# A change to a kernel

A Trainium2 kernel in Tile for eight cores. Each change is traced through the code before it is run; then its result is given, and at the end why.

## The inputs

From the reference program:

~~~python
kernel_name = 'mk_seq_postln_d1_jaxref_r8_e687d2'
_drawn_inputs = setup_float32
def setup_float32(seed: int=0):
    np.random.seed(seed)
    _w = jnp.asarray
    def _L0_attn_setup():
        import jax, jax.numpy as jnp
        import numpy as np
        DIM = 128
        HEADS = 16
        HEAD_DIM = DIM // HEADS
        FEAT = 32
        B, N = (4, 512)
        def _elu1(x):
            return jnp.where(x > 0, x + 1.0, jnp.exp(x))
        key = jax.random.key(0)
        k_x, k_qkv, k_proj, k_wo, k_bo = jax.random.split(key, 5)
        x = jax.random.normal(k_x, (B, N, DIM), dtype=jnp.float32)
        w_qkv = jax.random.normal(k_qkv, (DIM, 3 * DIM), dtype=jnp.float32) * (1.0 / np.sqrt(DIM))
        proj_matrix = jax.random.normal(k_proj, (HEADS, HEAD_DIM, FEAT), dtype=jnp.float32) * (1.0 / np.sqrt(HEAD_DIM))
        w_out = jax.random.normal(k_wo, (DIM, DIM), dtype=jnp.float32) * (1.0 / np.sqrt(DIM))
        b_out = jax.random.normal(k_bo, (DIM,), dtype=jnp.float32) * 0.01
        return {'x': x, 'w_qkv': w_qkv, 'proj_matrix': proj_matrix, 'w_out': w_out, 'b_out': b_out}
    _L0_attn_in = _L0_attn_setup()
    def _L0_ffn_setup():
        import jax, jax.numpy as jnp
        import numpy as np
        B, S, H, F, E = (4, 256, 128, 512, 8)
        key = jax.random.key(0)
        ks = jax.random.split(key, 8)
        s = 1.0 / np.sqrt(H)
        sf = 1.0 / np.sqrt(F)
        return {'x': jax.random.normal(ks[0], (B, S, H), jnp.float32), 'wr': jax.random.uniform(ks[1], (H, E), jnp.float32, -s, s), 'br': jax.random.uniform(ks[2], (E,), jnp.float32, -s, s), 'w1': jax.random.uniform(ks[3], (E, H, F), jnp.float32, -s, s), 'b1': jax.random.uniform(ks[4], (E, F), jnp.float32, -s, s), 'w2': jax.random.uniform(ks[5], (E, F, H), jnp.float32, -sf, sf), 'b2': jax.random.uniform(ks[6], (E, H), jnp.float32, -sf, sf)}
    _L0_ffn_in = _L0_ffn_setup()
    _d = {'L0_attn_x': _L0_attn_in['x'], 'L0_attn_w_qkv': _L0_attn_in['w_qkv'], 'L0_attn_proj_matrix': _L0_attn_in['proj_matrix'], 'L0_attn_w_out': _L0_attn_in['w_out'], 'L0_attn_b_out': _L0_attn_in['b_out'], 'L0_ffn_wr': _L0_ffn_in['wr'], 'L0_ffn_br': _L0_ffn_in['br'], 'L0_ffn_w1': _L0_ffn_in['w1'], 'L0_ffn_b1': _L0_ffn_in['b1'], 'L0_ffn_w2': _L0_ffn_in['w2'], 'L0_ffn_b2': _L0_ffn_in['b2']}
    _x0 = _d['L0_attn_x']
    _d['L0_attn_x'] = jax.random.normal(jax.random.fold_in(jax.random.key(0), 1), (4, 1024, 128), dtype=_x0.dtype)
    del _x0
    return _d
def setup_float32(seed=0):
    import zlib
    import numpy as np
    out = dict(_drawn_inputs(seed))
    spreads = {}
    factors = {'L0_ffn_b1': 3.144}
    for name, (base, spread) in spreads.items():
        noise = np.random.default_rng([zlib.crc32(name.encode()), seed]).standard_normal(out[name].shape)
        drawn = base * np.exp(spread * noise) if base else spread * noise
        out[name] = jnp.asarray(drawn.astype(out[name].dtype))
    for name, factor in factors.items():
        out[name] = (out[name] * factor).astype(out[name].dtype)
    return out
def setup_inputs():
    return {k: jnp.asarray(v).astype(jnp.bfloat16) for k, v in setup_float32(0).items()}
~~~

## The kernel

This version passes the check below.

~~~python
import ml_dtypes
import numpy as np
from concourse import bass, mybir
from concourse.libnrt import (
    TRN2_NUM_CORES_PER_NODE,
    PhysicalAddress,
    get_dma_mask_from_physical,
    logical_to_physical_core_id,
)
NODE = TRN2_NUM_CORES_PER_NODE
BF = mybir.dt.bfloat16
FH = mybir.dt.float16
F32 = mybir.dt.float32
ALU = mybir.AluOpType
ACTF = mybir.ActivationFunctionType
AX = mybir.AxisListType
E, CAP = 8, 64
OFF = 1024.0
def input_shard_spec():
    return {"L0_attn_x": (("core_a", "core_b"), "hbm", None)}
def _const_c():
    p = np.arange(128)
    m64 = (p[:, None] // 32 == (np.arange(64)[None, :] % 32) // 8).astype(np.float32)
    return m64.astype(ml_dtypes.bfloat16)
def _const_d():
    p = np.arange(128)
    tri = (p[:, None] < p[None, :]).astype(np.float32) - OFF * np.eye(128)
    e64 = (p[:, None] == 0) * np.tile(np.arange(8) * 64.0, 2)[None, :]
    ind4 = np.zeros((128, 512))
    ind4[0:4] = np.kron(np.eye(4), np.ones((1, 128)))
    return np.concatenate([tri, e64, ind4], 1).astype(ml_dtypes.bfloat16)
def _const_fh():
    iota = np.tile(np.arange(512) - OFF, (128, 1))
    return np.concatenate([iota, np.eye(128)], 1).astype(np.float16)
def _const_f32():
    p = np.arange(128)
    return (np.arange(8)[None, :] * 64.0 + (p % 64)[:, None] - OFF).astype(np.float32)
def kernel(tc, ins, outs):
    nc = tc.nc
    out = outs[0]
    x = ins["L0_attn_x"]
    cc_d = nc.inline_tensor(_const_c(), name="ccd")
    cd_d = nc.inline_tensor(_const_d(), name="cdd")
    cfh_d = nc.inline_tensor(_const_fh(), name="cfhd")
    cf32_d = nc.inline_tensor(_const_f32(), name="cf32d")
    V, S, G, T = nc.vector, nc.scalar, nc.gpsimd, nc.tensor
    PE, ACT, DVE = mybir.EngineType.PE, mybir.EngineType.Activation, mybir.EngineType.DVE
    POOL = mybir.EngineType.Pool
    with tc.sbuf_pool(name="sb", bufs=1) as sb, tc.psum_pool(name="ps", bufs=1) as ps:
        def st(shape, dt, name):
            return sb.tile(shape, dt, name=name)
        def bank(b, shape, name, dt=F32):
            return ps.tile(shape, dt, name=name, tag=f"B{b}", bufs=1)
        kvp = st([128, 4, 64], BF, "kvp")
        kvrx = st([128, 4, 64], BF, "kvrx")
        mine = [st([128, 2, 128], BF, f"mine{g}") for g in range(2)]
        every = [st([128, 8, 2, 128], BF, f"every{g}") for g in range(2)]
        with tc.collective(
            replica_groups=[list(range(8))], shared_outs=[kvrx[:], every[0][:], every[1][:]], sems=3
        ) as cc, tc.manual_schedule(engines={PE, ACT, DVE, POOL}):
            s_kv, *s_out = cc.sems
            x_sb = st([128, 4, 128], BF, "x_sb")
            wqkv = st([128, 384], BF, "wqkv")
            proj = st([128, 32], BF, "proj")
            m64 = st([128, 64], BF, "m64")
            hmask = st([128, 16], BF, "hmask")
            iwr = st([128, 136], BF, "iwr")
            cd = st([128, 656], BF, "cd")
            cen = st([128, 128], BF, "cen")
            cfh = st([128, 640], FH, "cfh")
            pcol = st([128, 8], F32, "pcol")
            wo = st([128, 128], BF, "wo")
            brow = st([128, 2, 136], BF, "brow")
            bcol = st([128, 1], BF, "bcol")
            br_sb = st([128, 8], BF, "br_sb")
            w1 = st([128, 8, 512], BF, "w1")
            w2 = st([128, 8, 4, 128], BF, "w2")
            b1 = st([128, 8, 128], BF, "b1")
            b2b = st([128, 8, 128], BF, "b2b")
            b1cb = st([128, 4], BF, "b1cb")
            b1c = st([128, 4], F32, "b1c")
            ones = st([128, 128], BF, "ones")
            one0 = st([128, 128], BF, "one0")
            m1 = st([128, 1], F32, "m1")
            eps8 = st([128, 1], F32, "eps8")
            vaug = st([128, 4, 4, 64], BF, "vaug")
            zer = st([128, 128], BF, "zer")
            ident = iwr[:, 8:136]
            wr = st([128, 8], BF, "wr")
            wrl = st([128, 8], BF, "wrl")
            nc.sync.dma_start(out=x_sb[:], in_=x.rearrange("b (p i) d -> p (b i) d", p=128))
            nc.scalar.dma_start(out=wqkv[:], in_=ins["L0_attn_w_qkv"][:, :])
            nc.sync.dma_start(out=proj[:], in_=ins["L0_attn_proj_matrix"].rearrange("h d f -> (h d) f"))
            nc.scalar.dma_start(out=m64[:], in_=cc_d[:, :])
            S.preload_act_table_set("natural_log_exp_and_others")
            V.memset(one0[:], 0.0)
            V.memset(one0[0:1, :], 1.0)
            V.memset(ones[:], 1.0)
            V.memset(ident, 0.0)
            G.affine_select(
                out=ident, in_=ident, compare_op=ALU.not_equal, fill=1.0, base=0,
                pattern=[[-1, 128]], channel_multiplier=1,
            )
            G.memset(hmask[:], 1.0)
            G.affine_select(
                out=hmask[:], in_=hmask[:], compare_op=ALU.is_ge, fill=0.0, base=0,
                pattern=[[-8, 16]], channel_multiplier=1,
            )
            G.affine_select(
                out=hmask[:], in_=hmask[:], compare_op=ALU.is_ge, fill=0.0, base=7,
                pattern=[[8, 16]], channel_multiplier=-1,
            )
            V.memset(m1[:], -1.0)
            V.memset(vaug[:, :, :, 32:64], 1.0)
            V.memset(zer[:], 0.0)
            V.memset(br_sb[:], 0.0)
            V.memset(brow[:], 0.0)
            V.memset(b1[:], 0.0)
            V.memset(eps8[:], 1e-8)
            nc.sync.dma_start(out=wo[:], in_=ins["L0_attn_w_out"][:, :])
            nc.sync.dma_start(out=wr[:], in_=ins["L0_ffn_wr"][:, :])
            nc.sync.dma_start(out=bcol[:], in_=ins["L0_attn_b_out"].rearrange("(p o) -> p o", o=1))
            nc.sync.dma_start(out=w1[:], in_=ins["L0_ffn_w1"].rearrange("e h f -> h e f"))
            nc.sync.dma_start(
                out=brow[0:1, :, 8:136],
                in_=ins["L0_attn_b_out"].rearrange("(o u p) -> o u p", o=1, u=1).to_broadcast([1, 2, 128]),
            )
            nc.sync.dma_start(out=br_sb[0:1, :], in_=ins["L0_ffn_br"].rearrange("(o p) -> o p", o=1))
            nc.sync.dma_start(out=cd[:], in_=cd_d[:, :])
            nc.sync.dma_start(out=b1[0:4, :, :], in_=ins["L0_ffn_b1"].rearrange("e (k m) -> k e m", k=4))
            tri = cd[:, 0:128]
            e64 = cd[:, 128:144].rearrange("p (j e) -> p j e", j=2)
            ind4 = cd[:, 144:656].rearrange("p (k c) -> p k c", k=4)
            iota = cfh[:, 0:512]
            identh = cfh[:, 512:640]
            def fill(tile_ap, src=ones, stop=False):
                T.matmul(tile_ap, lhsT=one0[:], rhs=src[:].unsqueeze(1).to_broadcast([128, 4, 128]), start=True, stop=stop)
            def q4(t):
                return t[:].rearrange("p (a b) -> p a b", a=4)
            kps = []
            for i in range(4):
                kp = bank(i, [128, 512], f"kp{i}")
                fill(q4(kp), stop=(i == 3))
                kps.append(kp)
            bd = st([128, 512], BF, "bd")
            def mkbd(eng, lo, hi):
                eng.tensor_tensor(
                    bd[:, 32 * lo : 32 * hi].rearrange("p (h f) -> p h f", h=hi - lo),
                    proj[:].unsqueeze(1).to_broadcast([128, hi - lo, 32]),
                    hmask[:, lo:hi].unsqueeze(2).to_broadcast([128, hi - lo, 32]),
                    ALU.mult,
                )
            mkbd(G, 0, 8)
            G.tensor_scalar(cen[:], ident, -1.0 / 128, None, ALU.add)
            xT = st([128, 512], BF, "xT")
            xT_ps = [bank(4, [128, 256], "xT_ps0", BF), bank(7, [128, 256], "xT_ps1", BF)]
            for i in range(4):
                T.transpose(xT_ps[i // 2][:, i % 2 * 128 : i % 2 * 128 + 128], x_sb[:, (0, 2, 1, 3)[i], :], ident)
            V.tensor_copy(xT[:, 0:256], xT_ps[0][:])
            S.copy(xT[:, 256:512], xT_ps[1][:])
            mkbd(V, 8, 16)
            kT = st([128, 512], BF, "kT")
            qT = st([128, 512], BF, "qT")
            kT_ps = [bank(5 + h, [128, 256], f"kT_ps{h}") for h in range(2)]
            T.matmul(kps[3][:, 0:128], lhsT=one0[:], rhs=ones[:], start=True, stop=True)
            for h in range(2):
                c = slice(256 * h, 256 * h + 256)
                T.matmul(kT_ps[h][:], lhsT=wqkv[:, 128:256], rhs=xT[:, c], start=True, stop=True)
            V.tensor_copy(kT[:, 0:256], kT_ps[0][:])
            S.copy(kT[:, 256:512], kT_ps[1][:])
            v_ps = bank(7, [128, 4, 4, 32], "v_ps")
            def vproj(q):
                T.matmul(v_ps[:, q, :, :], lhsT=xT[:, q * 128 : (q + 1) * 128], rhs=wqkv[:, 256:384], start=True, stop=True)
            vproj(0)
            vproj(1)
            qT_ps = bank(4, [128, 512], "qT_ps")
            def kproj(i):
                T.matmul(kps[i][:], lhsT=kT[:, i * 128 : (i + 1) * 128], rhs=bd[:], start=False, stop=True)
            kproj(0)
            vproj(2)
            vproj(3)
            V.tensor_copy(vaug[:, :, :, 0:32], v_ps[:])
            kproj(1)
            fill(q4(kps[3]))
            T.matmul(qT_ps[:], lhsT=wqkv[:, 0:128], rhs=xT[:], start=True, stop=True)
            kproj(2)
            kproj(3)
            def ex(pp, nm):
                e_ = st([128, 512], BF, nm + "e")
                S.activation(e_[:], pp[:], ACTF.Exp, bias=m1[:])
                return e_
            def elu(e_, pp, nm):
                r_ = st([128, 512], BF, nm + "r")
                V.scalar_tensor_tensor(r_[:], e_[:], 1.0, pp[:], ALU.min, ALU.max)
                return r_
            wps = bank(6, [128, 2, 128], "woT_ps", BF)
            T.transpose(wps[:, 0, :], wo[:], ident)
            woT = st([128, 128], BF, "woT")
            wrc_ps = bank(7, [128, 8], "wrc_ps")
            T.matmul(wrc_ps[:], lhsT=cen[:], rhs=wr[:], start=True, stop=True)
            kes = [ex(kps[i], f"k{i}") for i in range(4)]
            wrcf = st([128, 8], F32, "wrcf")
            S.copy(qT[:], qT_ps[:])
            S.copy(wrcf[:], wrc_ps[:])
            S.copy(woT[:], wps[:, 0, :])
            G.tensor_copy(iwr[:, 0:8], wrcf[:])
            G.tensor_tensor(wrl[:], wrcf[:], iwr[:, 0:8], ALU.subtract)
            kel = [elu(kes[i], kps[i], f"k{i}") for i in range(4)]
            kv_ps = bank(5, [128, 4, 64], "kv_ps")
            T.matmul(kv_ps[:], lhsT=one0[:], rhs=zer[:].unsqueeze(1).to_broadcast([128, 2, 128]), start=True, stop=False)
            def kvacc(i):
                for g in range(4):
                    T.matmul(
                        kv_ps[:, g, :],
                        lhsT=kel[i][:, g * 128 : (g + 1) * 128],
                        rhs=vaug[:, i, g, :],
                        start=False,
                        stop=(i == 3 and g == 3),
                    )
            qps = []
            def qfill(g, b):
                qps.append(bank(b, [128, 512], f"qp{g}"))
                fill(q4(qps[g]))
            def qproj(g):
                T.matmul(qps[g][:], lhsT=bd[:, g * 128 : (g + 1) * 128], rhs=qT[:], start=False, stop=True)
            kvacc(0)
            qfill(0, 0)
            kvacc(1)
            qfill(1, 1)
            kvacc(2)
            qproj(0)
            kvacc(3)
            qproj(1)
            qfill(2, 7)
            qproj(2)
            qfill(3, 2)
            qproj(3)
            misc_ps = bank(6, [128, 32], "misc_ps")
            T.matmul(misc_ps[:, 0:8], lhsT=woT[:], rhs=iwr[:, 0:8], start=True, stop=False)
            T.matmul(misc_ps[:, 0:8], lhsT=woT[:], rhs=wrl[:], start=False, stop=True)
            T.matmul(misc_ps[:, 16:24], lhsT=one0[:], rhs=br_sb[:], start=True, stop=True)
            T.matmul(misc_ps[0:1, 24:32], lhsT=bcol[:], rhs=iwr[:, 0:8], start=True, stop=False)
            T.matmul(misc_ps[0:1, 24:32], lhsT=bcol[:], rhs=wrl[:], start=False, stop=True)
            wox = st([128, 136], BF, "wox")
            sbr = st([128, 8], F32, "sbr")
            qes = [ex(qps[g], f"q{g}") for g in range(4)]
            S.copy(brow[0:1, 0, 0:8], misc_ps[0:1, 24:32])
            S.copy(brow[0:1, 1, 0:8], misc_ps[0:1, 24:32])
            S.copy(wox[:, 0:8], misc_ps[:, 0:8])
            S.copy(sbr[:], misc_ps[:, 16:24])
            V.tensor_tensor(kvp[:], kv_ps[:], m64[:].unsqueeze(1).to_broadcast([128, 4, 64]), ALU.mult)
            nc.scalar.dma_start(out=w2[:], in_=ins["L0_ffn_w2"].rearrange("e (k p) h -> p e k h", k=4))
            nc.scalar.dma_start(out=b2b[:], in_=ins["L0_ffn_b2"][:, :].unsqueeze(0).to_broadcast([128, 8, 128]))
            qel = [elu(qes[g], qps[g], f"q{g}") for g in range(3)]
            q3r = st([128, 512], BF, "q3r")
            for h in range(2):
                c = slice(256 * h, 256 * h + 256)
                V.scalar_tensor_tensor(q3r[:, c], qes[3][:, c], 1.0, qps[3][:, c], ALU.min, ALU.max)
            qel.append(q3r)
            def phys(arm, r):
                return logical_to_physical_core_id(
                    arm.logical % NODE - arm.logical % 8 + r, arm.node_id_4, trn_type="TRN2"
                )
            n_kv = None
            for arm in tc.SwitchCoreId([mybir.EngineType.Pool], n=4 * NODE):
                pd = phys(arm, (arm.logical % 8) ^ 1)
                mask = get_dma_mask_from_physical(arm.pa.phys, pd)
                pa = PhysicalAddress.from_phys(pd)
                cc.remote_dma(
                    kvrx[:], kvp[:], remote_sem=s_kv, pid=pa.pnc, routing_id=arm.pa.rid, dma_engine_mask=mask
                )
                cnt = bin(mask).count("1")
                assert n_kv in (None, cnt)
                n_kv = cnt
            cc.wait_inc(s_kv, n_kv, acquire=[kvrx[:]])
            kvs = st([128, 4, 64], BF, "kvs")
            G.tensor_tensor(kvs[:], kvp[:], kvrx[:], ALU.add)
            nc.sync.dma_start(out=cfh[:], in_=cfh_d[:, :])
            nc.sync.dma_start(out=pcol[:], in_=cf32_d[:, :])
            nc.sync.dma_start(out=b1cb[:], in_=ins["L0_ffn_b1"][5, :].rearrange("(k m) -> m k", k=4))
            G.tensor_copy(b1c[:], b1cb[:])
            nd = [bank(3, [128, 2, 256], "nd0"), bank(4, [128, 2, 256], "nd1")]
            for _ in range(3):
                fill(nd[0][:].rearrange("p a (b c) -> p (a b) c", b=2), ones, stop=True)
            for h in range(2):
                fill(nd[h][:].rearrange("p a (b c) -> p (a b) c", b=2), zer)
            G.tensor_copy(wox[:, 8:136], wo[:])
            def ndacc(h):
                for d in range(2):
                    for g in range(4):
                        T.matmul(
                            nd[h][32 * g : 32 * g + 32, d, :],
                            lhsT=kvs[:, g, 32 * (1 - d) : 32 * (1 - d) + 32],
                            rhs=qel[g][:, 256 * h : 256 * h + 256],
                            start=False,
                            stop=(d == 1),
                            tile_position=(0, 32 * g),
                        )
            y_pss = [bank(6, [128, 2, 136], "y_ps0"), bank(5, [128, 2, 136], "y_ps1")]
            def yinit(g):
                T.matmul(y_pss[g][:], lhsT=one0[:], rhs=brow[:], start=True, stop=False)
                for j in range(2):
                    i = 2 * g + j
                    T.matmul(y_pss[g][:, j, :], lhsT=xT[:, i * 128 : i * 128 + 128], rhs=iwr[:], start=False, stop=False)
                    T.matmul(y_pss[g][:, j, 0:8], lhsT=xT[:, i * 128 : i * 128 + 128], rhs=wrl[:], start=False, stop=False)
            for h in range(2):
                ndacc(h)
            yinit(0)
            yinit(1)
            cums = [bank(0, [128, 2, 8], "cum0"), bank(1, [128, 2, 8], "cum1")]
            for g in range(2):
                T.matmul(cums[g][:], lhsT=one0[:], rhs=e64, start=True, stop=False)
            dmy = bank(7, [128, 512], "dmy")
            for _ in range(3):
                fill(q4(dmy), stop=True)
            z = [st([128, 256], F32, f"z{h}") for h in range(2)]
            aT = st([128, 512], BF, "aT")
            for h in range(2):
                S.activation(z[h][:], nd[h][:, 0, :], ACTF.Ln, bias=eps8[:])
            for h in range(2):
                S.activation(z[h][:], z[h][:], ACTF.Exp, scale=-1.0)
                V.tensor_tensor(aT[:, 256 * h : 256 * h + 256], nd[h][:, 1, :], z[h][:], ALU.mult)
                for j in range(2):
                    i = 2 * h + j
                    T.matmul(y_pss[h][:, j, :], lhsT=aT[:, i * 128 : i * 128 + 128], rhs=wox[:], start=False, stop=(j == 1))
            eps5 = st([128, 1], F32, "eps5")
            V.memset(eps5[:], 1e-5)
            def rsq(o, i):
                S.activation(o, i, ACTF.Ln, bias=eps5[:])
                S.activation(o, o, ACTF.Exp, scale=-0.5)
            h_pss = {}
            def hrep(e, b, n):
                t = bank(b, [128, 4, 128], f"hd{b}_{n}")
                for _ in range(n):
                    T.matmul(t[:], lhsT=b1[:, e, :], rhs=ind4, start=True, stop=True)
            def hinit(e, b):
                h_pss[e] = bank(b, [128, 4, 128], f"h_ps{e}")
                T.matmul(h_pss[e][:], lhsT=b1[:, e, :], rhs=ind4, start=True, stop=False)
            x1 = st([128, 4, 128], BF, "x1")
            oh = st([128, 4, 8], BF, "oh")
            stats = st([128, 4, 6], F32, "stats")
            mv = st([128, 4, 2], F32, "mv")
            rstd = st([128, 4], F32, "rstd")
            nmr = st([128, 4], F32, "nmr")
            slot = st([128, 4], F32, "slot")
            sc = st([128, 4, 8], F32, "sc")
            mx = st([128, 4], F32, "mx")
            P = st([128, 4, 512], BF, "P")
            xg = st([128, 8, 2, 64], BF, "xg")
            slotB = st([128, 256], FH, "slotB")
            slot16 = st([128, 4], FH, "slot16")
            sbrb = sbr[:].unsqueeze(1).to_broadcast([128, 2, 8])
            def gsl(g):
                return slice(2 * g, 2 * g + 2)
            def bn(g):
                for j in range(2):
                    V.bn_stats(stats[:, 2 * g + j, :], y_pss[g][:, j, 8:136])
            def ag(g):
                for j in range(2):
                    V.bn_aggr(mv[:, 2 * g + j, :], stats[:, 2 * g + j, :])
                rsq(rstd[:, gsl(g)], mv[:, gsl(g), 1])
            def r_sc(g):
                for j in range(2):
                    i = 2 * g + j
                    V.scalar_tensor_tensor(sc[:, i, :], y_pss[g][:, j, 0:8], rstd[:, i : i + 1], sbr[:], ALU.mult, ALU.add)
            def r_max(g):
                V.tensor_reduce(mx[:, gsl(g)], sc[:, gsl(g), :], AX.X, ALU.max)
            def r_oh(g):
                sl = gsl(g)
                V.tensor_tensor(oh[:, sl, :], sc[:, sl, :], mx[:, sl].unsqueeze(2).to_broadcast([128, 2, 8]), ALU.is_ge)
                T.matmul(cums[g][:], lhsT=tri, rhs=oh[:, sl, :], start=False, stop=False)
                T.matmul(cums[g][:, 1, :], lhsT=ones[:], rhs=oh[:, 2 * g, :], start=False, stop=True)
            def r_nmr(g):
                V.scalar_tensor_tensor(nmr[:, gsl(g)], mv[:, gsl(g), 0], -1.0, rstd[:, gsl(g)], ALU.mult, ALU.mult)
            def r_x1(g):
                for j in range(2):
                    i = 2 * g + j
                    S.activation(x1[:, i, :], y_pss[g][:, j, 8:136], ACTF.Identity, bias=nmr[:, i : i + 1], scale=rstd[:, i : i + 1])
            def slots(g):
                G.tensor_copy(slot16[:, gsl(g)], slot[:, gsl(g)])
                for j in range(2):
                    i = 2 * g + j
                    V.tensor_scalar(P[:, i, :], iota, slot[:, i : i + 1], None, ALU.is_equal)
            hrep(0, 3, 7)
            bn(0)
            ag(0)
            bn(1)
            ag(1)
            r_nmr(0)
            r_sc(0)
            r_max(0)
            r_oh(0)
            r_nmr(1)
            r_sc(1)
            hrep(0, 3, 2)
            hinit(0, 3)
            r_x1(0)
            r_x1(1)
            S.preload_act_table_set("gelu_and_others")
            r_max(1)
            V.tensor_reduce(slot[:, 0:2], cums[0][:], AX.X, ALU.min)
            r_oh(1)
            slots(0)
            hinit(1, 6)
            xg0 = bank(7, [128, 512], "xg0")
            for j in range(2):
                T.matmul(xg0[:], lhsT=x1[:, j, :], rhs=P[:, j, :], start=(j == 0), stop=(j == 1))
            V.tensor_reduce(slot[:, 2:4], cums[1][:], AX.X, ALU.min)
            slots(1)
            hinit(2, 5)
            V.tensor_copy(xg[:, :, 0, :], xg0[:].rearrange("p (e c) -> p e c", e=8))
            xg1 = [bank(2, [128, 256], "xg1a"), bank(4, [128, 256], "xg1b")]
            for q in range(2):
                for j in range(2):
                    T.matmul(xg1[q][:], lhsT=x1[:, 2 + j, :], rhs=P[:, 2 + j, 256 * q : 256 * q + 256], start=(j == 0), stop=(j == 1))
                (V.tensor_copy if q == 0 else S.copy)(
                    xg[:, 4 * q : 4 * q + 4, 1, :], xg1[q][:].rearrange("p (e c) -> p e c", e=4)
                )
            hinit(3, 0)
            slotB_ps = bank(1, [128, 272], "slotB_ps")
            for i in range(4):
                g, j = divmod(i, 2)
                T.matmul(
                    slotB_ps[64 * g : 64 * g + 64, j * 128 : j * 128 + 128],
                    lhsT=slot16[:, i : i + 1].to_broadcast([128, 64]), rhs=identh, start=True, stop=True,
                )
            for j in range(2):
                T.matmul(
                    slotB_ps[:, 256:272].rearrange("p (g e) -> p g e", g=2),
                    lhsT=ones[:], rhs=oh[:, j : 4 : 2, :], start=(j == 0), stop=(j == 1),
                )
            pT = st([128, 8, 256], BF, "pT")
            y_sb = st([128, 8, 128], BF, "y_sb")
            ges, fps, raw = {}, {}, set()
            def hraw(e, b):
                h_pss[e] = bank(b, [128, 4, 128], f"h_ps{e}")
                raw.add(e)
            def H(e):
                ges[e] = sb.tile([128, 4, 128], BF, name=f"ge{e}", tag="ge", bufs=8)
                for k in range(4):
                    T.matmul(
                        h_pss[e][:, k, :], lhsT=w1[:, e, k * 128 : k * 128 + 128], rhs=xg[:, e, :, :],
                        start=(e in raw), stop=(e in raw or k == 3),
                    )
                if e in raw:
                    for k in range(4):
                        S.activation(ges[e][:, k, :], h_pss[e][:, k, :], ACTF.Gelu, bias=b1c[:, k : k + 1])
                else:
                    S.activation(ges[e][:], h_pss[e][:], ACTF.Gelu)
            def finit(es, b):
                f = bank(b, [128, len(es), 128], f"f_ps{es[0]}")
                for n, e in enumerate(es):
                    fps[e] = (f, n, es)
            def Fm(e):
                f, n, es = fps[e]
                for k in range(4):
                    T.matmul(f[:, n, :], lhsT=ges[e][:, k, :], rhs=w2[:, e, k, :], start=(k == 0), stop=(k == 3))
                if e == es[-1]:
                    V.tensor_tensor(y_sb[:, es[0] : e + 1, :], f[:], b2b[:, es[0] : e + 1, :], ALU.add)
            def mkpT(es):
                for e in es:
                    V.tensor_scalar(pT[:, e, :], slotB[:], pcol[:, e : e + 1], None, ALU.is_equal)
            o_pss = {}
            def oinit(i, b):
                o_pss[i] = bank(b, [128, 128], f"o_ps{i}")
                T.matmul(o_pss[i][:], lhsT=ident, rhs=x1[:, i, :], start=True, stop=False)
            def U(es):
                for j in range(2):
                    for e in es:
                        for g in range(2):
                            r = slice(64 * g, 64 * g + 64)
                            T.matmul(
                                o_pss[2 * g + j][:],
                                lhsT=pT[r, e, j * 128 : j * 128 + 128],
                                rhs=y_sb[r, e, :],
                                start=False,
                                stop=(e == 7),
                            )
            H(0)
            H(1)
            V.tensor_copy(slotB[:], slotB_ps[:, 0:256])
            cmax = st([1, 1], F32, "cmax")
            over = st([1, 1], mybir.dt.int32, "over")
            V.tensor_reduce(cmax[:], slotB_ps[0:1, 256:272], AX.X, ALU.max)
            mkpT([0, 1, 2, 3])
            V.tensor_scalar(over[:], cmax[:], float(CAP), None, ALU.is_gt)
            H(2)
            H(3)
            hinit(4, 7)
            finit([0, 1], 4)
            Fm(0)
            H(4)
            Fm(1)
            hraw(5, 2)
            H(5)
            finit([2, 3], 1)
            Fm(2)
            hinit(6, 3)
            H(6)
            mkpT([4, 5, 6, 7])
            Fm(3)
            hinit(7, 6)
            H(7)
            S.preload_act_table_set("natural_log_exp_and_others")
            finit([4, 5], 5)
            Fm(4)
            Fm(5)
            oinit(0, 2)
            oinit(1, 4)
            oinit(2, 3)
            oinit(3, 1)
            finit([6], 0)
            Fm(6)
            U([0, 1, 2, 3])
            finit([7], 7)
            Fm(7)
            U([4, 5])
            U([6])
            U([7])
            over_r = nc.values_load(over[0:1, 0:1], engines=[PE, ACT, DVE], min_val=0, max_val=1)
            with tc.If(over_r > 0):
                ohf = st([128, 4, 8], F32, "ohf")
                seen = st([128, 4], F32, "seen")
                V.memset(seen[:], 0.0)
                for e in range(8):
                    V.tensor_tensor(ohf[:, :, e], oh[:, :, e], seen[:], ALU.is_gt)
                    V.tensor_tensor(seen[:], oh[:, :, e], seen[:], ALU.max)
                x1T = st([128, 512], BF, "x1T")
                x1T_ps = bank(5, [128, 512], "x1T_ps", BF)
                for i in range(4):
                    T.transpose(x1T_ps[:, i * 128 : (i + 1) * 128], x1[:, i, :], ident)
                V.tensor_copy(x1T[:], x1T_ps[:])
                acc = st([128, 4, 128], F32, "acc")
                tmp = st([128, 4, 128], F32, "tmp")
                V.tensor_copy(acc[:], x1[:])
                gd = st([128, 4, 512], BF, "gd")
                for e in range(8):
                    for k in range(4):
                        hd = bank(6 if k % 2 else 0, [128, 4, 128], f"hd{e}_{k}")
                        T.matmul(hd[:], lhsT=b1[:, e, :], rhs=ind4[:, k : k + 1, :].to_broadcast([128, 4, 128]), start=True, stop=False)
                        T.matmul(hd[:], lhsT=w1[:, e, k * 128 : k * 128 + 128], rhs=x1T[:].rearrange("p (a b) -> p a b", a=4), start=False, stop=True)
                        S.activation(gd[:, k, :].rearrange("p (a b) -> p a b", a=4), hd[:], ACTF.Gelu)
                    fd = bank(5, [128, 4, 128], f"fd{e}")
                    for i in range(4):
                        for k in range(4):
                            T.matmul(fd[:, i, :], lhsT=gd[:, k, i * 128 : i * 128 + 128], rhs=w2[:, e, k, :], start=(k == 0), stop=(k == 3))
                    V.tensor_tensor(tmp[:], fd[:], b2b[:, e : e + 1, :].to_broadcast([128, 4, 128]), ALU.add)
                    for i in range(4):
                        V.scalar_tensor_tensor(acc[:, i, :], tmp[:, i, :], ohf[:, i, e : e + 1], acc[:, i, :], ALU.mult, ALU.add)
                for i in range(4):
                    V.tensor_copy(o_pss[i][:], acc[:, i, :])
                S.preload_act_table_set("natural_log_exp_and_others")
            st2 = st([128, 4, 6], F32, "st2")
            mv2 = st([128, 4, 2], F32, "mv2")
            rstd2 = st([128, 4], F32, "rstd2")
            nmr2 = st([128, 4], F32, "nmr2")
            def l2stats(t):
                for i in t:
                    V.bn_stats(st2[:, i, :], o_pss[i][:])
                for i in t:
                    V.bn_aggr(mv2[:, i, :], st2[:, i, :])
                sl = slice(t[0], t[1] + 1, t[1] - t[0])
                rsq(rstd2[:, sl], mv2[:, sl, 1])
            def l2apply(t):
                a, b = t
                V.scalar_tensor_tensor(nmr2[:, b : b + 1], mv2[:, b, 0:1], -1.0, rstd2[:, b : b + 1], ALU.mult, ALU.mult)
                V.tensor_scalar(mine[a % 2][:, a // 2, :], o_pss[a][:], mv2[:, a, 0:1], rstd2[:, a : a + 1], ALU.subtract, ALU.mult)
                S.activation(mine[b % 2][:, b // 2, :], o_pss[b][:], ACTF.Identity, bias=nmr2[:, b : b + 1], scale=rstd2[:, b : b + 1])
            l2stats((0, 2))
            for i in (1, 3):
                V.bn_stats(st2[:, i, :], o_pss[i][:])
            for i in (1, 3):
                V.bn_aggr(mv2[:, i, :], st2[:, i, :])
            l2apply((0, 2))
            rsq(rstd2[:, 1:4:2], mv2[:, 1:4:2, 1])
            l2apply((1, 3))
            ov = out.rearrange("b (h p i) d -> p (b h) i d", h=2, p=128)
            for arm in tc.SwitchCoreId([mybir.EngineType.Pool, mybir.EngineType.SP], n=4 * NODE):
                r = arm.logical % 8
                ps_ = arm.pa.phys
                pd = phys(arm, 0)
                if r:
                    pa = PhysicalAddress.from_phys(pd)
                    for g in range(2):
                        cc.remote_dma(
                            every[g][:, r, :, :], mine[g][:], remote_sem=s_out[g], pid=pa.pnc,
                            routing_id=arm.pa.rid, dma_engine_mask=get_dma_mask_from_physical(ps_, pd),
                        )
                else:
                    tot = sum(bin(get_dma_mask_from_physical(phys(arm, q), ps_)).count("1") for q in range(1, 8))
                    for g in range(2):
                        nc.sync.dma_start(out=ov[:, 0, 2 * g : 2 * g + 2, :], in_=mine[g][:])
                    for g in range(2):
                        cc.wait_inc(s_out[g], tot, acquire=[every[g][:]])
                        nc.sync.dma_start(out=ov[:, 1:8, 2 * g : 2 * g + 2, :], in_=every[g][:, 1:8, :, :])
~~~

## The check

Each version is built for the chip and then run in the instruction-level simulator with its race detector on. The run must end, and the outputs must be finite and agree with the reference within bounds. A version can fail by a data race, a semaphore race, a deadlock, NaN or inf, wrong values, a read of memory that it has not written, or a refusal by the build. The simulator fills memory that was never written with NaN and refuses most reads of bytes that still belong to an earlier tile. Tile gives a tile its slot at its first write; tiles of one tag take their slots in the order in which the code first writes them, while other ready work may be reordered; a deadlock over slots is found when the kernel is built. The race detector takes semaphore waits and drains, with what follows from them, as order. Queue order serves between TensorE's matmuls and transposes, except in the row-tile case below; on another engine it does not order a compute instruction's write after an earlier compute instruction's read, whatever the distance. It also counts as data races, when nothing orders them, two engines on one PSUM bank and 32-partition quadrant, reads included; two matmuls from different row tiles of one tiling mode into one bank and quadrant; and two Pool instructions in which different Q7 cores both read or both write the same 16 partitions, the cores being counted from each operand's start partition. A wait on an engine's compute instruction covers its earlier compute instructions. Most reads of SBUF or PSUM bytes last written under another tensor's name are refused, padding included.

## Change 1, to the kernel above

~~~diff
--- before.py
+++ after.py
@@ -16,6 +16,8 @@
 AX = mybir.AxisListType
 E, CAP = 8, 64
 OFF = 1024.0
+EPS_HI = float(np.float32(1e-8).astype(ml_dtypes.bfloat16))
+EPS_LO = float(np.float32(1e-8 - EPS_HI).astype(ml_dtypes.bfloat16))
 def input_shard_spec():
     return {"L0_attn_x": (("core_a", "core_b"), "hbm", None)}
 def _const_c():
@@ -82,7 +84,8 @@
             ones = st([128, 128], BF, "ones")
             one0 = st([128, 128], BF, "one0")
             m1 = st([128, 1], F32, "m1")
-            eps8 = st([128, 1], F32, "eps8")
+            one01 = st([128, 128], BF, "one01")
+            epsr = st([128, 1], BF, "epsr")
             vaug = st([128, 4, 4, 64], BF, "vaug")
             zer = st([128, 128], BF, "zer")
             ident = iwr[:, 8:136]
@@ -116,7 +119,10 @@
             V.memset(br_sb[:], 0.0)
             V.memset(brow[:], 0.0)
             V.memset(b1[:], 0.0)
-            V.memset(eps8[:], 1e-8)
+            V.memset(one01[:], 0.0)
+            V.memset(one01[0:2, :], 1.0)
+            V.memset(epsr[:], EPS_LO)
+            V.memset(epsr[0:1, :], EPS_HI)
             nc.sync.dma_start(out=wo[:], in_=ins["L0_attn_w_out"][:, :])
             nc.sync.dma_start(out=wr[:], in_=ins["L0_ffn_wr"][:, :])
             nc.sync.dma_start(out=bcol[:], in_=ins["L0_attn_b_out"].rearrange("(p o) -> p o", o=1))
@@ -171,18 +177,17 @@
             v_ps = bank(7, [128, 4, 4, 32], "v_ps")
             def vproj(q):
                 T.matmul(v_ps[:, q, :, :], lhsT=xT[:, q * 128 : (q + 1) * 128], rhs=wqkv[:, 256:384], start=True, stop=True)
-            vproj(0)
-            vproj(1)
+            for q in range(4):
+                vproj(q)
+            S.copy(vaug[:, :, :, 0:32], v_ps[:])
             qT_ps = bank(4, [128, 512], "qT_ps")
             def kproj(i):
                 T.matmul(kps[i][:], lhsT=kT[:, i * 128 : (i + 1) * 128], rhs=bd[:], start=False, stop=True)
             kproj(0)
-            vproj(2)
-            vproj(3)
-            V.tensor_copy(vaug[:, :, :, 0:32], v_ps[:])
+            T.matmul(qT_ps[:], lhsT=wqkv[:, 0:128], rhs=xT[:], start=True, stop=True)
+            V.tensor_copy(qT[:], qT_ps[:])
             kproj(1)
             fill(q4(kps[3]))
-            T.matmul(qT_ps[:], lhsT=wqkv[:, 0:128], rhs=xT[:], start=True, stop=True)
             kproj(2)
             kproj(3)
             def ex(pp, nm):
@@ -200,9 +205,7 @@
             T.matmul(wrc_ps[:], lhsT=cen[:], rhs=wr[:], start=True, stop=True)
             kes = [ex(kps[i], f"k{i}") for i in range(4)]
             wrcf = st([128, 8], F32, "wrcf")
-            S.copy(qT[:], qT_ps[:])
             S.copy(wrcf[:], wrc_ps[:])
-            S.copy(woT[:], wps[:, 0, :])
             G.tensor_copy(iwr[:, 0:8], wrcf[:])
             G.tensor_tensor(wrl[:], wrcf[:], iwr[:, 0:8], ALU.subtract)
             kel = [elu(kes[i], kps[i], f"k{i}") for i in range(4)]
@@ -223,27 +226,30 @@
                 fill(q4(qps[g]))
             def qproj(g):
                 T.matmul(qps[g][:], lhsT=bd[:, g * 128 : (g + 1) * 128], rhs=qT[:], start=False, stop=True)
+            qfill(0, 0)
+            qproj(0)
             kvacc(0)
-            qfill(0, 0)
+            qfill(1, 1)
             kvacc(1)
-            qfill(1, 1)
+            qproj(1)
             kvacc(2)
-            qproj(0)
+            qfill(2, 7)
             kvacc(3)
-            qproj(1)
-            qfill(2, 7)
             qproj(2)
             qfill(3, 2)
             qproj(3)
+            wox = st([128, 136], BF, "wox")
+            sbr = st([128, 8], F32, "sbr")
+            qes = [ex(qps[0], "q0")]
+            S.copy(woT[:], wps[:, 0, :])
             misc_ps = bank(6, [128, 32], "misc_ps")
             T.matmul(misc_ps[:, 0:8], lhsT=woT[:], rhs=iwr[:, 0:8], start=True, stop=False)
             T.matmul(misc_ps[:, 0:8], lhsT=woT[:], rhs=wrl[:], start=False, stop=True)
             T.matmul(misc_ps[:, 16:24], lhsT=one0[:], rhs=br_sb[:], start=True, stop=True)
             T.matmul(misc_ps[0:1, 24:32], lhsT=bcol[:], rhs=iwr[:, 0:8], start=True, stop=False)
             T.matmul(misc_ps[0:1, 24:32], lhsT=bcol[:], rhs=wrl[:], start=False, stop=True)
-            wox = st([128, 136], BF, "wox")
-            sbr = st([128, 8], F32, "sbr")
-            qes = [ex(qps[g], f"q{g}") for g in range(4)]
+            qes += [ex(qps[g], f"q{g}") for g in range(1, 4)]
+            qel = [elu(qes[0], qps[0], "q0")]
             S.copy(brow[0:1, 0, 0:8], misc_ps[0:1, 24:32])
             S.copy(brow[0:1, 1, 0:8], misc_ps[0:1, 24:32])
             S.copy(wox[:, 0:8], misc_ps[:, 0:8])
@@ -251,7 +257,7 @@
             V.tensor_tensor(kvp[:], kv_ps[:], m64[:].unsqueeze(1).to_broadcast([128, 4, 64]), ALU.mult)
             nc.scalar.dma_start(out=w2[:], in_=ins["L0_ffn_w2"].rearrange("e (k p) h -> p e k h", k=4))
             nc.scalar.dma_start(out=b2b[:], in_=ins["L0_ffn_b2"][:, :].unsqueeze(0).to_broadcast([128, 8, 128]))
-            qel = [elu(qes[g], qps[g], f"q{g}") for g in range(3)]
+            qel += [elu(qes[g], qps[g], f"q{g}") for g in range(1, 3)]
             q3r = st([128, 512], BF, "q3r")
             for h in range(2):
                 c = slice(256 * h, 256 * h + 256)
@@ -284,6 +290,7 @@
                 fill(nd[0][:].rearrange("p a (b c) -> p (a b) c", b=2), ones, stop=True)
             for h in range(2):
                 fill(nd[h][:].rearrange("p a (b c) -> p (a b) c", b=2), zer)
+                T.matmul(nd[h][:, 0, :], lhsT=one01[:], rhs=epsr[:].to_broadcast([128, 256]), start=False, stop=False)
             G.tensor_copy(wox[:, 8:136], wo[:])
             def ndacc(h):
                 for d in range(2):
@@ -307,16 +314,17 @@
                 ndacc(h)
             yinit(0)
             yinit(1)
-            cums = [bank(0, [128, 2, 8], "cum0"), bank(1, [128, 2, 8], "cum1")]
-            for g in range(2):
-                T.matmul(cums[g][:], lhsT=one0[:], rhs=e64, start=True, stop=False)
+            cs = bank(0, [128, 304], "cs")
+            cums = [cs[:, 16 * g : 16 * g + 16].rearrange("p (j e) -> p j e", j=2) for g in range(2)]
+            cnt = cs[:, 32:48]
+            slotB_ps = cs[:, 48:304]
             dmy = bank(7, [128, 512], "dmy")
             for _ in range(3):
                 fill(q4(dmy), stop=True)
             z = [st([128, 256], F32, f"z{h}") for h in range(2)]
             aT = st([128, 512], BF, "aT")
             for h in range(2):
-                S.activation(z[h][:], nd[h][:, 0, :], ACTF.Ln, bias=eps8[:])
+                S.activation(z[h][:], nd[h][:, 0, :], ACTF.Ln)
             for h in range(2):
                 S.activation(z[h][:], z[h][:], ACTF.Exp, scale=-1.0)
                 V.tensor_tensor(aT[:, 256 * h : 256 * h + 256], nd[h][:, 1, :], z[h][:], ALU.mult)
@@ -368,7 +376,8 @@
             def r_oh(g):
                 sl = gsl(g)
                 V.tensor_tensor(oh[:, sl, :], sc[:, sl, :], mx[:, sl].unsqueeze(2).to_broadcast([128, 2, 8]), ALU.is_ge)
-                T.matmul(cums[g][:], lhsT=tri, rhs=oh[:, sl, :], start=False, stop=False)
+                T.matmul(cums[g], lhsT=one0[:], rhs=e64, start=True, stop=False)
+                T.matmul(cums[g], lhsT=tri, rhs=oh[:, sl, :], start=False, stop=False)
                 T.matmul(cums[g][:, 1, :], lhsT=ones[:], rhs=oh[:, 2 * g, :], start=False, stop=True)
             def r_nmr(g):
                 V.scalar_tensor_tensor(nmr[:, gsl(g)], mv[:, gsl(g), 0], -1.0, rstd[:, gsl(g)], ALU.mult, ALU.mult)
@@ -381,7 +390,8 @@
                 for j in range(2):
                     i = 2 * g + j
                     V.tensor_scalar(P[:, i, :], iota, slot[:, i : i + 1], None, ALU.is_equal)
-            hrep(0, 3, 7)
+            hrep(0, 3, 6)
+            hinit(0, 3)
             bn(0)
             ag(0)
             bn(1)
@@ -392,23 +402,22 @@
             r_oh(0)
             r_nmr(1)
             r_sc(1)
-            hrep(0, 3, 2)
-            hinit(0, 3)
+            hinit(3, 1)
             r_x1(0)
             r_x1(1)
             S.preload_act_table_set("gelu_and_others")
             r_max(1)
-            V.tensor_reduce(slot[:, 0:2], cums[0][:], AX.X, ALU.min)
+            V.tensor_reduce(slot[:, 0:2], cums[0], AX.X, ALU.min)
             r_oh(1)
             slots(0)
             hinit(1, 6)
             xg0 = bank(7, [128, 512], "xg0")
             for j in range(2):
                 T.matmul(xg0[:], lhsT=x1[:, j, :], rhs=P[:, j, :], start=(j == 0), stop=(j == 1))
-            V.tensor_reduce(slot[:, 2:4], cums[1][:], AX.X, ALU.min)
+            V.tensor_reduce(slot[:, 2:4], cums[1], AX.X, ALU.min)
             slots(1)
             hinit(2, 5)
-            V.tensor_copy(xg[:, :, 0, :], xg0[:].rearrange("p (e c) -> p e c", e=8))
+            S.copy(xg[:, :, 0, :], xg0[:].rearrange("p (e c) -> p e c", e=8))
             xg1 = [bank(2, [128, 256], "xg1a"), bank(4, [128, 256], "xg1b")]
             for q in range(2):
                 for j in range(2):
@@ -416,19 +425,19 @@
                 (V.tensor_copy if q == 0 else S.copy)(
                     xg[:, 4 * q : 4 * q + 4, 1, :], xg1[q][:].rearrange("p (e c) -> p e c", e=4)
                 )
-            hinit(3, 0)
-            slotB_ps = bank(1, [128, 272], "slotB_ps")
-            for i in range(4):
-                g, j = divmod(i, 2)
-                T.matmul(
-                    slotB_ps[64 * g : 64 * g + 64, j * 128 : j * 128 + 128],
-                    lhsT=slot16[:, i : i + 1].to_broadcast([128, 64]), rhs=identh, start=True, stop=True,
-                )
-            for j in range(2):
-                T.matmul(
-                    slotB_ps[:, 256:272].rearrange("p (g e) -> p g e", g=2),
-                    lhsT=ones[:], rhs=oh[:, j : 4 : 2, :], start=(j == 0), stop=(j == 1),
-                )
+            hinit(4, 7)
+            def mkslotB():
+                for i in range(4):
+                    g, j = divmod(i, 2)
+                    T.matmul(
+                        slotB_ps[64 * g : 64 * g + 64, j * 128 : j * 128 + 128],
+                        lhsT=slot16[:, i : i + 1].to_broadcast([128, 64]), rhs=identh, start=True, stop=True,
+                    )
+                for j in range(2):
+                    T.matmul(
+                        cnt.rearrange("p (g e) -> p g e", g=2),
+                        lhsT=ones[:], rhs=oh[:, j : 4 : 2, :], start=(j == 0), stop=(j == 1),
+                    )
             pT = st([128, 8, 256], BF, "pT")
             y_sb = st([128, 8, 128], BF, "y_sb")
             ges, fps, raw = {}, {}, set()
@@ -464,36 +473,35 @@
             def oinit(i, b):
                 o_pss[i] = bank(b, [128, 128], f"o_ps{i}")
                 T.matmul(o_pss[i][:], lhsT=ident, rhs=x1[:, i, :], start=True, stop=False)
-            def U(es):
-                for j in range(2):
-                    for e in es:
-                        for g in range(2):
-                            r = slice(64 * g, 64 * g + 64)
-                            T.matmul(
-                                o_pss[2 * g + j][:],
-                                lhsT=pT[r, e, j * 128 : j * 128 + 128],
-                                rhs=y_sb[r, e, :],
-                                start=False,
-                                stop=(e == 7),
-                            )
+            def U(j):
+                for e in range(8):
+                    for g in range(2):
+                        r = slice(64 * g, 64 * g + 64)
+                        T.matmul(
+                            o_pss[2 * g + j][:],
+                            lhsT=pT[r, e, j * 128 : j * 128 + 128],
+                            rhs=y_sb[r, e, :],
+                            start=False,
+                            stop=(e == 7),
+                        )
             H(0)
             H(1)
-            V.tensor_copy(slotB[:], slotB_ps[:, 0:256])
+            mkslotB()
+            V.tensor_copy(slotB[:], slotB_ps)
             cmax = st([1, 1], F32, "cmax")
             over = st([1, 1], mybir.dt.int32, "over")
-            V.tensor_reduce(cmax[:], slotB_ps[0:1, 256:272], AX.X, ALU.max)
+            V.tensor_reduce(cmax[:], cnt[0:1, :], AX.X, ALU.max)
             mkpT([0, 1, 2, 3])
             V.tensor_scalar(over[:], cmax[:], float(CAP), None, ALU.is_gt)
             H(2)
             H(3)
-            hinit(4, 7)
             finit([0, 1], 4)
             Fm(0)
             H(4)
             Fm(1)
             hraw(5, 2)
             H(5)
-            finit([2, 3], 1)
+            finit([2, 3], 0)
             Fm(2)
             hinit(6, 3)
             H(6)
@@ -508,15 +516,13 @@
             oinit(0, 2)
             oinit(1, 4)
             oinit(2, 3)
-            oinit(3, 1)
-            finit([6], 0)
+            oinit(3, 0)
+            finit([6], 1)
             Fm(6)
-            U([0, 1, 2, 3])
             finit([7], 7)
             Fm(7)
-            U([4, 5])
-            U([6])
-            U([7])
+            U(0)
+            U(1)
             over_r = nc.values_load(over[0:1, 0:1], engines=[PE, ACT, DVE], min_val=0, max_val=1)
             with tc.If(over_r > 0):
                 ohf = st([128, 4, 8], F32, "ohf")
@@ -536,7 +542,7 @@
                 gd = st([128, 4, 512], BF, "gd")
                 for e in range(8):
                     for k in range(4):
-                        hd = bank(6 if k % 2 else 0, [128, 4, 128], f"hd{e}_{k}")
+                        hd = bank(6 if k % 2 else 1, [128, 4, 128], f"hd{e}_{k}")
                         T.matmul(hd[:], lhsT=b1[:, e, :], rhs=ind4[:, k : k + 1, :].to_broadcast([128, 4, 128]), start=True, stop=False)
                         T.matmul(hd[:], lhsT=w1[:, e, k * 128 : k * 128 + 128], rhs=x1T[:].rearrange("p (a b) -> p a b", a=4), start=False, stop=True)
                         S.activation(gd[:, k, :].rearrange("p (a b) -> p a b", a=4), hd[:], ACTF.Gelu)
~~~

### Trace

1. The diff, hunk by hunk.
 - Constants `EPS_HI`, `EPS_LO`.
 - Tiles: `eps8` goes; `one01` [128,128] BF and `epsr` [128,1] BF come, with four V memsets.
 - The four `vproj` run together, the `vaug` copy moves from V to S, and `qT_ps` and its copy (now on V) move ahead of `kproj(1)`.
 - The `qT` and `woT` copies leave their old place on S; `woT` returns after `ex(qps[0])`.
 - `qfill`/`qproj`/`kvacc` are reordered, and `qes`/`qel` split.
 - One eps matmul per `nd[h]`.
 - `cum0`, `cum1` and `slotB_ps` merge into `cs` [128,304] in bank 0. The e64 seeding moves into `r_oh`, and Ln loses its bias.
 - `hrep(0,3,6)`, then `hinit(0,3)` early, `hinit(3,1)`, `hinit(4,7)` early; `xg0` copied by S.
 - `mkslotB` runs after `H(1)`. `U` is ordered by j. `f_ps2` goes to bank 0, `o_ps3` to 0, `f_ps6` to 1, and `hd` in the If to 1.

2. Epsilon. `one01` is 1 on rows 0 and 1, and `epsr` is HI on row 0 and LO elsewhere. Each output is thus the sum over k of `one01[k,m]*epsr[k,n]`, which is HI + LO, about 1e-8. Both values are normal in bf16 (LO is at most about 2e-11). The target `nd[h][:, 0, :]` is 256 columns and the broadcast is [128,256]. Is slot 0 the denominator? `ndacc` with d=0 takes `kvs[:, g, 32:64]`, the columns built from ones, so yes. The matmul has `start=False` after `fill(..., zer)` with `start=True` over all 512 columns, so the bits are set and it adds, as the Trainium skill's PSUM page describes. `ndacc` also has `start=False`. Ln without a bias has a precedent in form in `ACTF.Exp, scale=-1.0`. No use of `eps8` is left. Values agree with the old bias to fp32 rounding.

3. Early projections. Bank 7: `xT_ps1` is read by `S.copy(xT[:, 256:512]...)`, then `v_ps` is written by four `vproj`, each starting the bank. `start=True` clears bits, not data, so q=0 survives q=3. `S.copy(vaug[:, :, :, 0:32], v_ps[:])` follows in code, and `wrc_ps` takes bank 7 later. The copy has a [128,4,4,32] shape on both sides; ScalarE may read PSUM and write SBUF. The other half of `vaug` is V's memset.
 Bank 4: `xT_ps0` is read by V before `qT_ps` is written. PE goes `kproj(0)`, qT, `kproj(1)`. V's `qT` copy waits only for qT_ps. V's earlier work is xT, `mkbd(V, 8, 16)` and kT, none of which waits on anything later. No cycle.

4. Attention middle. Does `qfill(0,0)` ahead of `kvacc(0)` block? It needs kp0 released: `kes[0]` on S and `kel[0]` on V, both earlier in code and dependent only on `kproj(0)`. `qfill(1,1)` needs `kel[1]`, `qfill(2,7)` needs `S.copy(wrcf)`, and `qfill(3,2)` needs `kel[2]`; all precede. Each `qproj(g)` follows its own `qfill(g)`.
 S now runs kes 0..3, wrcf, `ex(qps[0])`, woT, qes 1..3. `ex(qps[0])` needs `qproj(0)`, whose inputs are `bd` and `qT`; `qT` is V's early copy. Bank 6: wps is last read by `S.copy(woT...)`, which comes before misc_ps's first write. PE's misc matmuls wait for woT on S, and S waits there only for `qproj(0)`, earlier on PE. Then `brow`, `wox` and `sbr` copies follow misc. `qel` ends as q0, q1, q2, `q3r` in order. V's `elu(qes[0])` sits before `kvp` and waits only on S. Closed.

5. Shared `cs`. Size is 304*4 = 1216 bytes, within a 2 KiB bank. Columns: cums0 0-15, cums1 16-31, cnt 32-47, slotB 48-303, disjoint. Previous tenant qp0 is last read by `elu(qes[0]...)`, earlier.
 Does one group's `start=True` wreck another? The chain for g=0 is e64 (start), tri, ones on `[:, 1, :]`, with nothing else entering bank 0 between: they are consecutive on PE. For g=1 the start clears bits over the bank, but cums0 is finished; its data stays. `V.tensor_reduce(slot[:, 0:2], cums[0]...)` also precedes `r_oh(1)` in code. Then slotB's four matmuls each start and stop, and cnt j=0 starts, j=1 adds with no matmul between. All correct.

6. Collision in `cs`: e64 of `r_oh(1)` does not read `oh`, so could it overlap V's reduce of cums0 in the same bank? The columns differ, but Tile serializes any same-bank pair of two engines within one tensor, and `cs` is one tensor, so the PE write waits for the earlier V read. The same closes `cums[1]` read against `mkslotB`, and slotB/cnt reads against `finit([2, 3], 0)`, whose first write waits for release of `cs`.
 Could that wait form a cycle? V's order is r_max(1), reduce slot 0:2, oh(1); the reduce needs only r_oh(0). No.

7. Name reuse: `cnt` was the integer mask count in the first `SwitchCoreId` loop. It is rebound to an AP after that loop, `mkslotB` uses it after rebinding, and the last switch does not use `cnt`. Harmless.

8. Expert banks.
 - Bank 3: nd0, hd3_6, h_ps0 (gelu in `H(0)`), h_ps6, o_ps2.
 - Bank 1: qp1 (read by elu), h_ps3 (read in `H(3)`), f_ps6 in `Fm(6)`, then `hd` in the If after V's add.
 - Bank 7: dmy, xg0 read by `S.copy`, then `hinit(4, 7)`, gelu in `H(4)`, then f_ps7.
 - Bank 0: cs, last read by the cmax reduce; f_ps2 read after `Fm(3)`; o_ps3, live through the If, which now avoids bank 0.
 - Banks 2, 4, 5, 6 keep their tenants.
 In every case the last read stands in code before the next first write. An early `hinit(e)` keeps its partial until `H(e)` adds with `start=False`; no other start enters that bank.

9. S and V around experts. `S.copy` of xg0 comes after the gelu preload; copy is in every table set per the Trainium skill's ScalarE page. S waits there on PE's xg0, which needs `x1` from S earlier and `P` from V. `H(0)` needs xg columns 0 (S) and 1 (V for e<4); both are earlier. `mkslotB` needs slot16 from Pool and `oh`, both done earlier. V's slotB copy now waits on PE's `H(1)`, which needs nothing from V beyond xg1a's copy. `mkpT([0..3])` follows the slotB copy. Closed.

10. `U(j)`: for j=0, e runs 0..7, g=0 into o_ps0 and g=1 into o_ps2. The two K=64 row tiles write different banks (2 and 3; for j=1, 4 and 0). Each o_ps sees one row tile plus the full-array `oinit`. All pT and y_sb are written before `U(0)` in code, including e=7 by `Fm(7)`; `stop` falls at e=7. Sums match the old ones up to order. The stats for (0, 2) then use tiles completed by `U(0)`.

11. Weighing. The riskiest new access is the e64 start in `r_oh(1)` into the bank V reads for cums0. It is closed by both being in the one tensor `cs`, with the reduce written first, and by completed groups keeping their data when bits clear. Bank handovers all run in code order, the epsilon arithmetic is equal, and new operands are legal. No fault was found; the forecast is a pass.

Verdict before the run: it passes the check (chance of passing: 87 in 100).

### Result

The version passed the check.

## Why change 1 passed

A near version deadlocked:

~~~text
concourse.bass_interp.DeadlockException: Deadlock detected!
Tile misc_ps_272 (needed by I-273, InstMatmult from kernel.py::242) is waiting for a slot of tag 'B6' of pool 'ps' (bufs=1); all of that tag's slots are held by woT_ps_217.
If the tiles on a line above must be live at the same time, raise bufs= for their tag or give some of them another tag.
Core 0, ins I-274, InstMatmult from kernel.py::243 deadlocked waiting for instruction I-273, InstMatmult from kernel.py::242 to start in instruction I-274
Core 0, ins I-275, InstMatmult from kernel.py::244 deadlocked waiting for instruction I-274, InstMatmult from kernel.py::243 to start in instruction I-275
[cut]
~~~

From that version to this one:

~~~diff
--- before.py
+++ after.py
@@ -239,4 +239,8 @@
             qfill(3, 2)
             qproj(3)
+            wox = st([128, 136], BF, "wox")
+            sbr = st([128, 8], F32, "sbr")
+            qes = [ex(qps[0], "q0")]
+            S.copy(woT[:], wps[:, 0, :])
             misc_ps = bank(6, [128, 32], "misc_ps")
             T.matmul(misc_ps[:, 0:8], lhsT=woT[:], rhs=iwr[:, 0:8], start=True, stop=False)
@@ -245,8 +249,4 @@
             T.matmul(misc_ps[0:1, 24:32], lhsT=bcol[:], rhs=iwr[:, 0:8], start=True, stop=False)
             T.matmul(misc_ps[0:1, 24:32], lhsT=bcol[:], rhs=wrl[:], start=False, stop=True)
-            wox = st([128, 136], BF, "wox")
-            sbr = st([128, 8], F32, "sbr")
-            qes = [ex(qps[0], "q0")]
-            S.copy(woT[:], wps[:, 0, :])
             qes += [ex(qps[g], f"q{g}") for g in range(1, 4)]
             qel = [elu(qes[0], qps[0], "q0")]
~~~

The change moves the `woT` copy off its old place on S, closer to the next tenant of the bank that it reads. Like every bank tag, bank 6 has `bufs=1`. `woT_ps` (`wps`) holds it until its last reader, `S.copy(woT[:], wps[:, 0, :])`, and `misc_ps` takes it at its first write, the matmul with `lhsT=woT[:]`. In this version the copy is written after `qes = [ex(qps[0], "q0")]` and before `misc_ps = bank(6, ...)`, so the slot is free and `woT` is filled. S waits there only for `qproj(0)`, which PE has issued earlier.

In the near version the same copy stood after the misc matmuls. The message names exactly that: `misc_ps_272` waits for tag 'B6', "all of that tag's slots are held by woT_ps_217". The holder's last read came later in code than the newcomer's first write. That copy also writes `woT`, which the misc matmuls ahead of it in code read, so it has to follow them, while the first of them waits for the bank that only the copy can release. Moving the four lines up is the whole difference between the runs.

The deciding rule, from the check's text and the message: tiles of one tag take the slot in the order of their first writes, and an access of the old tile that has to follow the new tile's first write closes a circle. Writing every access of the old tile before that first write, as this version does, avoids it.

On a chip. No chip run of this version is shown, and a pass in the simulator leaves that open.

The trace in hindsight. The forecast was right. Step 4 decided it: `S.copy(woT...)` "comes before misc_ps's first write", with S waiting only for `qproj(0)`. The near version's message confirms that this order carries the case.

Step 9 is short where it says that PE's `H(1)` "needs nothing from V beyond xg1a's copy". Through xg0 and xg1, `H(1)` also depends on V's `P` and `slot`, but these stand before xg1a's copy on V, so the step holds.

The build settles the doubt over slot cycles, and the run settles the doubts over bank 0 for the simulator only.

To carry over. When a copy out of a PSUM tile is moved in a kernel with one slot per bank tag, check that it still stands in code before the first write of the next tile of that tag.
